# A change to a kernel

A Trainium2 kernel in Tile for eight cores. Each change is traced through the code before it is run; then its result is given, and at the end why.

## The inputs

From the reference program:

~~~python
kernel_name = 'mk_prb_d1_jaxref_r4_629cec'
~~~

The reference program's inputs, by name, type and shape, before any split over the cores:

~~~text
L0_attn_x: bfloat16 [2, 2048, 256]
L0_attn_W_dq: bfloat16 [256, 64]
L0_attn_W_uq: bfloat16 [64, 256]
L0_attn_W_dkv: bfloat16 [256, 64]
L0_attn_W_uk: bfloat16 [64, 256]
L0_attn_W_uv: bfloat16 [64, 256]
L0_attn_W_o: bfloat16 [256, 256]
L0_ffn_ln1_w: bfloat16 [256]
L0_ffn_ln1_b: bfloat16 [256]
L0_ffn_q_w: bfloat16 [256, 256]
L0_ffn_q_b: bfloat16 [256]
L0_ffn_k_w: bfloat16 [256, 256]
L0_ffn_k_b: bfloat16 [256]
L0_ffn_v_w: bfloat16 [256, 256]
L0_ffn_v_b: bfloat16 [256]
L0_ffn_o_w: bfloat16 [256, 256]
L0_ffn_o_b: bfloat16 [256]
L0_ffn_ln2_w: bfloat16 [256]
L0_ffn_ln2_b: bfloat16 [256]
L0_ffn_router_w: bfloat16 [256, 16]
L0_ffn_fc1_w: bfloat16 [16, 256, 1024]
L0_ffn_fc1_b: bfloat16 [16, 1024]
L0_ffn_fc2_w: bfloat16 [16, 1024, 256]
L0_ffn_fc2_b: bfloat16 [16, 256]
~~~

## The kernel

This version passes the check below. Parts that the changes do not touch are left out, as marked.

~~~python
import numpy as np
import ml_dtypes
import concourse.bass as bass
from concourse import mybir
from concourse.kernels.custom_comms.mesh import tile_mesh_allgather_device, tile_mesh_alltoall_device
BF = mybir.dt.bfloat16
F32 = mybir.dt.float32
I32 = mybir.dt.int32
U32 = mybir.dt.uint32
AF = mybir.ActivationFunctionType
ALU = mybir.AluOpType
AX = mybir.AxisListType
# ... lines 13 to 28 left out
def _tables():
    bf = ml_dtypes.bfloat16
    t = {}
    t["ident"] = np.eye(128).astype(bf)
    t["identf"] = np.eye(128).astype(np.float32)
    c = np.eye(256) - 1.0 / 256
    t["cmat"] = np.ascontiguousarray(c.reshape(2, 128, 256).transpose(1, 0, 2)).astype(bf)
    p = np.arange(128)
    idn2 = np.zeros((128, 2, 128), np.float32)
    msk2 = np.zeros((128, 2, 128), np.float32)
    for h in range(2):
        q = (p % 64) + 64 * h
        idn2[p, h, q] = 1
        msk2[:, h, :] = np.where(p[None, :] > q[:, None], NEG, 0.0)
    t["idn2"] = idn2.astype(bf)
    t["msk2"] = msk2.astype(bf)
    mskt = np.zeros((128, 2, 128), np.float32)
    for h in range(2):
        mskt[:, h, :] = np.where(p[None, :] < ((p % 64) + 64 * h)[:, None], NEG, 0.0)
    t["mskt"] = mskt.astype(bf)
# ... lines 49 to 51 left out
    m5 = np.stack([eq(b), eq(b) & lt(q), eq(b) & eq(q), eq(b) & eq(q) & lt(j), lt(b), np.ones((128, 128), bool)], 1)
    t["rmat"] = m5.astype(np.float32).astype(bf)
    percore = np.zeros((8, 128, 12), np.float32)
    for c in range(8):
        percore[c, :, 0:8] = np.arange(8)[None, :] < c
        percore[c, :, 8:12] = c * 512 + np.arange(4)[None, :] * 128 + p[:, None]
    t["percore"] = percore
    t["iota"] = np.tile(np.stack([np.arange(16), np.arange(16) * 512.0], 0)[None], (128, 1, 1)).astype(np.float32)
    return t
def kernel(tc, ins, outs):
    nc = tc.nc
    out = outs[0]
    g = {k[3:]: v for k, v in ins.items()}
    pid = nc.partition_id()
    tb = {k: nc.inline_tensor(v, name="tbl_" + k) for k, v in _tables().items()}
    from contextlib import ExitStack
    es = ExitStack()
    with es:
        cst = es.enter_context(tc.sbuf_pool(name="cst", bufs=1))
        wk = es.enter_context(tc.sbuf_pool(name="wk", bufs=2))
        pp = es.enter_context(tc.sbuf_pool(name="pp", bufs=4))
        ps = es.enter_context(tc.psum_pool(name="ps", bufs=2))
        dr = es.enter_context(tc.tile_pool(name="dr", bufs=1, space=bass.MemoryType.DRAM))
        def st_tile(shape=None, dtype=F32):
            return ps.tile(shape or [128, 512], dtype, tag="st", name="st", bufs=3)
        def mx_tile():
            return ps.tile([128, 2, 512], F32, tag="mx", name="mx", bufs=2)
        def pv_tile():
            return ps.tile([128, 512], F32, tag="pv", name="pv", bufs=1)
        def const(name, shape, dtype, src, eng=None):
            t = cst.tile(shape, dtype, name=name)
            (eng or nc.sync).dma_start(out=t[:], in_=src)
# ... lines 84 to 94 left out
        for n, k in enumerate(("q", "k", "v")):
            nc.scalar.dma_start(out=wqkv[:, :, n, :], in_=g[f"ffn_{k}_w"].rearrange("(h p) c -> p h c", p=128))
        ln1 = cst.tile([128, 2, 2], BF, name="ln1")
        with nc.allow_non_contiguous_dma(reason="small vectors"):
# ... lines 99 to 108 left out
        bcast = lambda v, n: v.rearrange("(o n) -> o n", o=1).broadcast_to([128, n])
        bB = cst.tile([128, 192], BF, name="bB")
        for n, k in enumerate(("q", "k", "v")):
            nc.scalar.dma_start(out=bB[:, 64 * n : 64 * n + 64], in_=bcast(g[f"ffn_{k}_b"], 64))
        idn2 = const("idn2", [128, 2, 128], BF, tb["idn2"][:, :, :])
        msk2 = const("msk2", [128, 2, 128], BF, tb["msk2"][:, :, :])
        mskt = const("mskt", [128, 2, 128], BF, tb["mskt"][:, :, :])
# ... lines 116 to 119 left out
        for n in range(2):
            z = cst.tile([128, 4, 2, 2, 4, 64], BF, name=f"zb{n}")
            nc.gpsimd.memset(z[:], 0.0)
            nc.gpsimd.memset(z[:, :, :, 1, :, 32:33].rearrange("p t a h o -> p (t a) (h o)"), 1.0)
            Zb.append(z)
        whl = cst.tile([128, 2, 2, 384], BF, name="whl")
        lnf = cst.tile([128, 2, 2], F32, name="lnf")
        nc.vector.tensor_scalar(out=lnf[:, 0, :], in0=ln1[:, 0, :], scalar1=0.25, scalar2=None, op0=ALU.mult)
        nc.vector.tensor_copy(out=lnf[:, 1, :], in_=ln1[:, 0, :])
        wTp = st_tile([128, 2, 512], BF)
        for h in range(2):
            nc.tensor.transpose(wTp[:, 0, h * 128 : h * 128 + 128], wdd[:, h, :], ident[:])
        wT = cst.tile([128, 2, 128], BF, name="wT")
        nc.scalar.copy(out=wT[:], in_=wTp[:, 0, 0:256].rearrange("p (h c) -> p h c", h=2))
        mq = st_tile()
        for h in range(2):
            nc.tensor.matmul(mq[:, h * 64 : h * 64 + 64], wT[0:64, h, :], wu[0:64, 0, :], start=True, stop=True)
        mk = st_tile()
        for h in range(2):
            nc.tensor.matmul(mk[:, h * 128 : h * 128 + 128], wT[64:128, h, :], wu[64:128, :, :].rearrange("p a c -> p (a c)"), start=True, stop=True)
        for h in range(2):
            for lo, hi, src, k in ((0, 64, wqkv[:, h, 0, :], 0), (64, 192, wqkv[:, h, 1:3, :].rearrange("p n c -> p (n c)"), 1)):
                nc.vector.tensor_scalar(out=whl[:, 0, h, lo:hi], in0=src, scalar1=lnf[:, k, h : h + 1], scalar2=None, op0=ALU.mult)
                nc.vector.scalar_tensor_tensor(out=whl[:, 1, h, lo:hi], in0=src, scalar=lnf[:, k, h : h + 1], in1=whl[:, 0, h, lo:hi], op0=ALU.mult, op1=ALU.subtract)
        for src, lo, w, sc in ((mq, 192, 64, 0.25), (mk, 256, 128, 1.0)):
            sv = src[:, 0 : 2 * w].rearrange("p (h c) -> p h c", h=2)
            nc.scalar.activation(out=whl[:, 0, :, lo : lo + w], in_=sv, func=AF.Copy, scale=sc)
            nc.vector.scalar_tensor_tensor(out=whl[:, 1, :, lo : lo + w], in0=sv, scalar=sc, in1=whl[:, 0, :, lo : lo + w], op0=ALU.mult, op1=ALU.subtract)
        wc = cst.tile([128, 2, 2, 384], BF, name="wc")
        for ho in range(2):
            m = st_tile()
            n = 0
            for hl in range(2):
                for hi in range(2):
                    nc.tensor.matmul(m[:, 0:384], cmat[:, hi, ho * 128 : ho * 128 + 128], whl[:, hl, hi, :], start=n == 0, stop=n == 3)
                    n += 1
            nc.scalar.copy(out=wc[:, 0, ho, :], in_=m[:, 0:384])
            nc.vector.tensor_tensor(out=wc[:, 1, ho, :], in0=m[:, 0:384], in1=wc[:, 0, ho, :], op=ALU.subtract)
        lnb = cst.tile([128, 2, 128], BF, name="lnb")
        for h in range(2):
            nc.gpsimd.tensor_copy(out=lnb[:, h, :], in_=ln1[:, 1, h : h + 1].to_broadcast([128, 128]))
        bias = cst.tile([128, 192], F32, name="bias")
        m = st_tile()
        for h in range(2):
            nc.tensor.matmul(m[:, 0:192], lnb[:, h, :], wqkv[:, h, :, :].rearrange("p n c -> p (n c)"), start=h == 0, stop=h == 1)
        nc.vector.tensor_tensor(out=bias[:], in0=m[:, 0:192], in1=bB[:], op=ALU.add)
        nc.vector.tensor_scalar(out=bias[:, 0:64], in0=bias[:, 0:64], scalar1=0.25, scalar2=None, op0=ALU.mult)
        QT = {}
        KT = {}
        VV = []
        for c in range(4):
            for a in range(2):
                QT[a, c] = cst.tile([128, 2, 512], BF, name=f"qt{a}{c}")
                KT[a, c] = cst.tile([128, 2, 512], BF, name=f"kt{a}{c}")
            v = cst.tile([128, 2, 4, 4, 32], BF, name=f"vv{c}")
# ... lines 175 to 192 stand in the diff
            rr = wk.tile([128, 2, 4], F32, name="rr", tag="rr", bufs=2)
# ... lines 194 to 254 stand in the diff
                for pair in range(2):
                    r = hh * 8 + pair * 4
                    nc.sync.dma_start(
# ... lines 258 to 299 stand in the diff
                    nc.tensor.transpose(
                        tp[:, half, 64 * b : 64 * b + 64],
# ... lines 302 to 310 stand in the diff
        obB = const("obB", [128, 256], BF, bcast(g["ffn_o_b"], 256), nc.gpsimd)
        w2B = const("w2B", [128, 256], BF, bcast(g["ffn_ln2_w"], 256), nc.gpsimd)
        b2B = const("b2B", [128, 256], BF, bcast(g["ffn_ln2_b"], 256), nc.gpsimd)
        rmat = const("rmat", [128, 6, 128], BF, tb["rmat"][:, :, :])
        iot = const("iot", [128, 2, 16], F32, tb["iota"][:, :, :])
        pc = const("pc", [128, 12], F32, tb["percore"][bass.ds(pid, 1), :, :].rearrange("o p c -> (o p) c"))
        x_own = cst.tile([128, 4, 256], BF, name="x_own")
        xv = g["attn_x"].rearrange("b (i q s j) d -> b i q s j d", i=4, q=4, s=8)
        for i in range(4):
            for b in range(2):
                for q in range(4):
                    nc.sync.dma_start(
                        out=x_own[64 * b + 16 * q : 64 * b + 16 * q + 16, i, :],
                        in_=xv[b, i, q, bass.ds(pid, 1), :, :].rearrange("o j d -> (o j) d"),
                    )
        base = [cst.tile([128, 256], F32, name=f"base{i}") for i in range(4)]
        mvo = cst.tile([128, 4, 2], F32, name="mvo")
        def rsqrt(out_, var):
            n = var.shape[1]
# ... lines 330 to 425 stand in the diff
            mm(1, Tb[:].rearrange("p i e -> p (i e)"))
            for r in range(8):
                mm(2, mr[:, r, :])
# ... lines 429 to 479 stand in the diff
            nc.sync.dma_start(out=fc1[:, e], in_=g["ffn_fc1_w"][e].rearrange("(h p) f -> p h f", p=128))
            nc.sync.dma_start(out=fc2[:, e], in_=g["ffn_fc2_w"][e].rearrange("(f p) d -> p f d", p=128))
        f1r = const("f1r", [16, 128], BF, g["ffn_fc1_b"].rearrange("e (f p) -> (e f) p", p=128))
        b2E = cst.tile([128, 2, 256], BF, name="b2E")
        for e in range(2):
            nc.gpsimd.dma_start(out=b2E[:, e, :], in_=g["ffn_fc2_b"][e : e + 1, :].broadcast_to([128, 256]))
        b2S = cst.tile([128, 2, 256], F32, name="b2S")
        nc.gpsimd.tensor_scalar(out=b2S[:], in0=b2E[:], scalar1=0.8, scalar2=None, op0=ALU.mult)
        tp = st_tile([128, 1024], BF)
        nc.tensor.transpose(tp[:, 0:16], f1r[:], ident[0:16, 0:16])
        f1b = cst.tile([128, 16], F32, name="f1b")
        nc.vector.tensor_copy(out=f1b[:], in_=tp[:, 0:16])
        eall = dr.tile([8, 2, 128, 4, 256], BF, name="eall")
        def experts(idu):
# ... lines 494 to 499 stand in the diff
                )
# ... lines 501 to 542 stand in the diff
            for b in range(2):
                for q in range(4):
# ... lines 545 to 567 stand in the diff
~~~

## The check

Each version is built for the chip and then run in the instruction-level simulator with its race detector on. The run must end, and the outputs must be finite and agree with the reference within bounds. A version can fail by a data race, a semaphore race, a deadlock, NaN or inf, wrong values, a read of memory that it has not written, or a refusal by the build. The simulator fills memory that was never written with NaN and refuses most reads of bytes that still belong to an earlier tile. Tile gives a tile its slot at its first write; tiles of one tag take their slots in the order in which the code first writes them, while other ready work may be reordered; a deadlock over slots is found when the kernel is built. The race detector takes semaphore waits and drains, with what follows from them, as order. Queue order serves between TensorE's matmuls and transposes, except in the row-tile case below; on another engine it does not order a compute instruction's write after an earlier compute instruction's read, whatever the distance. It also counts as data races, when nothing orders them, two engines on one PSUM bank and 32-partition quadrant, reads included; two matmuls from different row tiles of one tiling mode into one bank and quadrant; and two Pool instructions in which different Q7 cores both read or both write the same 16 partitions, the cores being counted from each operand's start partition. A wait on an engine's compute instruction covers its earlier compute instructions. Most reads of SBUF or PSUM bytes last written under another tensor's name are refused, padding included.

## Change 1, to the kernel above

~~~diff
--- before.py
+++ after.py
@@ -175,18 +175,102 @@
             nc.gpsimd.memset(v[:], 0.0)
             nc.gpsimd.memset(v[:, :, :, :, 16:17].rearrange("p a k h o -> p (a k) (h o)"), 1.0)
             VV.append(v)
+        clk = {"PE": 14.0, "ACT": 14.0, "DVE": 14.0, "POOL": 14.0}
+        free = {"st": [0.0] * 3, "mx": [0.0] * 2, "pt": [0.0] * 3, "pv": [0.0]}
+        events = {}
+        tasks = []
+        now = [14.0]
+        HOP = 0.2
+        class Task:
+            def __init__(self, gen, ready, prio):
+                self.gen, self.ready, self.prio = gen, ready, prio
+                self.step = None
+                self.done = False
+                self.pull()
+            def pull(self):
+                nxt = next(self.gen, None)
+                if nxt is None:
+                    self.done = True
+                    return
+                self.step = nxt
+        def fork(gen, prio=1, delay=0.0):
+            tasks.append((gen, now[0] + HOP + delay, prio))
+        def run(gens):
+            live = [Task(gen, 14.0, prio) for gen, prio in gens]
+            def adopt():
+                while tasks:
+                    gen, ready, prio = tasks.pop(0)
+                    t = Task(gen, ready, prio)
+                    if not t.done:
+                        live.append(t)
+            adopt()
+            while True:
+                live = [t for t in live if not t.done]
+                if not live:
+                    break
+                best = None
+                for n, t in enumerate(live):
+                    eng, cost = t.step[0], t.step[1]
+                    if eng == "EVT":
+                        if cost not in events:
+                            continue
+                        start = max(t.ready, events[cost])
+                        key = (start, -1, start, n)
+                    else:
+                        start = max(clk[eng], t.ready + (t.step[3] if len(t.step) > 3 else 0.0))
+                        ok = True
+                        for r, k in (t.step[2] if len(t.step) > 2 else {}).items():
+                            if k > 0:
+                                if len(free[r]) < k:
+                                    ok = False
+                                    break
+                                start = max(start, sorted(free[r])[k - 1])
+                        if not ok:
+                            continue
+                        key = (start, t.prio, t.ready, n)
+                    if best is None or key < best[0]:
+                        best = (key, t, start)
+                assert best is not None, [t.step for t in live]
+                _, t, start = best
+                eng, cost = t.step[0], t.step[1]
+                if eng == "EVT":
+                    t.ready = start
+                    now[0] = start - HOP
+                    t.pull()
+                else:
+                    end = start + cost
+                    clk[eng] = end
+                    for r, k in (t.step[2] if len(t.step) > 2 else {}).items():
+                        if k > 0:
+                            free[r] = sorted(free[r])[k:]
+                        else:
+                            free[r] += [end + HOP] * -k
+                    t.ready = end + HOP
+                    now[0] = end
+                    t.pull()
+                adopt()
+        def signal(name, delay=0.0):
+            events[name] = now[0] + HOP + delay; print("EV", name, round(events[name],1))
+        def act(n):
+            return 0.051 + 0.000833 * n
+        def dve(n):
+            return 0.064 + 0.001042 * n
         def project(c):
             xT = wk.tile([128, 2, 512], BF, name="xT", tag="xT", bufs=2)
+            yield "PE", 0.5, {"st": 1}
             t = st_tile([128, 2, 512], BF)
             for half in range(2):
                 for k in range(4):
                     nc.tensor.transpose(t[:, half, k * 128 : k * 128 + 128], x_tok[:, 4 * c + k, half * 128 : half * 128 + 128], ident[:])
+            yield "ACT", act(1024), {"st": -1}
             nc.scalar.copy(out=xT[:], in_=t[:])
             mv = wk.tile([128, 4, 2], F32, name="mv", tag="mv", bufs=2)
             for k in range(4):
+                yield "DVE", 0.41
                 bs = wk.tile([128, 6], F32, name="bs", tag="bs", bufs=4)
                 nc.vector.bn_stats(out=bs[:], in_=x_tok[:, 4 * c + k, :])
                 nc.vector.bn_aggr(out=mv[:, k, :], in_=bs[:])
+            yield "POOL", 2.2
             ve = wk.tile([128, 2, 4], F32, name="ve", tag="ve", bufs=2)
             nc.gpsimd.tensor_scalar(out=ve[:, 0, :], in0=mv[:, :, 1], scalar1=1.0 + EPS, scalar2=EPS * EPS, op0=ALU.mult, op1=ALU.add)
             nc.gpsimd.tensor_scalar(out=ve[:, 1, :], in0=mv[:, :, 1], scalar1=EPS, scalar2=None, op0=ALU.add)
@@ -194,61 +278,96 @@
             nc.gpsimd.tensor_tensor(out=rr[:], in0=ve[:], in1=halfc[:].rearrange("p (a b) -> p a b", a=2), op=ALU.pow)
             tq = wk.tile([128, 4, 2, 3, 64], F32, name="tq", tag="tq", bufs=2)
             z = Zb[c % 2]
+            def assemble(a, sl, first):
+                for qk in range(2):
+                    src = tq[:, sl, a, qk, :].rearrange("p t (h c) -> p t h c", h=4)
+                    zz = z[:, sl, a, qk]
+                    lo, hi2 = ((16, 48), (48, 16))[qk]
+                    n = sl.stop - sl.start
+                    yield "POOL", 0.1 + 0.17 * n
+                    nc.gpsimd.tensor_copy(out=zz[:, :, :, 0:16], in_=src)
+                    nc.gpsimd.tensor_copy(out=zz[:, :, :, hi2 : hi2 + 16], in_=zz[:, :, :, 0:16])
+                    if first:
+                        yield "DVE", 0.15
+                        nc.vector.tensor_tensor(out=zz[:, :, :, lo : lo + 16], in0=src, in1=zz[:, :, :, 0:16], op=ALU.subtract)
+                    else:
+                        yield "POOL", 0.1 + 0.15 * n
+                        nc.gpsimd.tensor_tensor(out=zz[:, :, :, lo : lo + 16], in0=src, in1=zz[:, :, :, 0:16], op=ALU.subtract)
             for k in range(4):
+                yield "PE", 0.7, {"st": 1}
                 m = st_tile()
                 n = 0
                 for hl in range(2):
                     for h in range(2):
                         nc.tensor.matmul(m[:, 0:384], xT[:, h, k * 128 : k * 128 + 128], wc[:, hl, h, :], start=n == 0, stop=n == 3)
                         n += 1
+                yield "DVE", 0.27
                 nc.vector.scalar_tensor_tensor(
                     out=tq[:, k, 0].rearrange("p n c -> p (n c)"), in0=m[:, 0:192], scalar=rr[:, 0, k : k + 1], in1=bias[:], op0=ALU.mult, op1=ALU.add
                 )
+                yield "ACT", 0.22, {"st": -1}
                 nc.scalar.activation(out=tq[:, k, 1].rearrange("p n c -> p (n c)"), in_=m[:, 192:384], func=AF.Copy, scale=rr[:, 1, k : k + 1])
-            groups = [(slice(k, k + 1), a) for a in range(2) for k in range(4)] if c == 0 else [(slice(0, 4), a) for a in range(2)]
-            for sl, a in groups:
+                if c == 0:
+                    yield from assemble(0, slice(k, k + 1), True)
+            for a in range(2):
+                if c > 0 or a == 1:
+                    yield from assemble(a, slice(0, 4), False)
                 for qk in range(2):
-                    src = tq[:, sl, a, qk, :].rearrange("p t (h c) -> p t h c", h=4)
-                    zz = z[:, sl, a, qk]
-                    lo, hi2 = ((16, 48), (48, 16))[qk]
-                    nc.gpsimd.tensor_copy(out=zz[:, :, :, 0:16], in_=src)
-                    nc.gpsimd.tensor_copy(out=zz[:, :, :, hi2 : hi2 + 16], in_=zz[:, :, :, 0:16])
-                    (nc.vector if c == 0 and a == 0 else nc.gpsimd).tensor_tensor(out=zz[:, :, :, lo : lo + 16], in0=src, in1=zz[:, :, :, 0:16], op=ALU.subtract)
-            for a in range(2):
-                for qk in range(2):
+                    yield "PE", 0.5, {"st": 1}
                     t = st_tile([128, 2, 512], BF)
                     for k in range(4):
                         for pair in range(2):
                             nc.tensor.transpose(t[:, pair, k * 128 : k * 128 + 128], z[:, k, a, qk, 2 * pair : 2 * pair + 2, :].rearrange("p h c -> p (h c)"), ident[:])
                     dst = (QT, KT)[qk][a, c]
                     if c == 0 and a == 0 and qk == 1:
+                        yield "DVE", 0.6, {"st": -1}
                         nc.vector.tensor_copy(out=dst[:], in_=t[:])
                     else:
+                        yield "ACT", act(1024), {"st": -1}
                         nc.scalar.copy(out=dst[:], in_=t[:])
+                signal(("qk", a, c))
+                yield "POOL", 0.34
                 nc.gpsimd.tensor_copy(
                     out=VV[c][:, a, :, :, 0:16], in_=tq[:, :, a, 2, :].rearrange("p t (h c) -> p t h c", h=4)
                 )
-        def row_max(a, i):
-            qt_ = QT[a, i]
-            mp = wk.tile([128, 2, 8, i + 1], F32, name="mp", tag=f"mp{i}", bufs=2)
-            for qt in range(4):
-                for pair in range(2):
-                    for j in range(i + 1):
-                        w = 512 if j < i else 128 * (qt + 1)
-                        m = mx_tile()
-                        for hh in range(2):
-                            sl = slice(64 * hh, 64 * hh + 64)
-                            nc.tensor.matmul(m[:, hh, 0:w], qt_[sl, pair, qt * 128 : qt * 128 + 128], KT[a, j][sl, pair, 0:w], start=True, stop=j < i)
-                        if j == i:
-                            for h in range(2):
-                                for hh in range(2):
-                                    sl = slice(64 * hh, 64 * hh + 64)
-                                    nc.tensor.matmul(m[:, hh, w - 128 : w], idn2[sl, h, :], msk2[sl, h, :], start=False, stop=h == 1)
-                        nc.vector.tensor_reduce(out=mp[:, :, pair * 4 + qt, j], in_=m[:, :, 0:w], axis=AX.X, op=ALU.max)
+                signal(("v", a, c))
+            signal(("proj", c))
+        def maxima(order):
+            for a, i in order:
+                for j in range(i + 1):
+                    yield "EVT", ("qk", a, j)
+                qt_ = QT[a, i]
+                mp = wk.tile([128, 2, 8, i + 1], F32, name="mp", tag=f"mp{i}", bufs=2)
+                left = [8 * (i + 1)]
+                def reduce_(m, w, col, j, a=a, i=i, mp=mp, qt_=qt_, left=left):
+                    yield "DVE", dve(2 * w), {"mx": -1}
+                    nc.vector.tensor_reduce(out=mp[:, :, col, j], in_=m[:, :, 0:w], axis=AX.X, op=ALU.max)
+                    left[0] -= 1
+                    if left[0] == 0:
+                        fork(finish_max(a, i, mp, qt_), 0)
+                for qt in range(4):
+                    for pair in range(2):
+                        for j in range(i + 1):
+                            w = 512 if j < i else 128 * (qt + 1)
+                            yield "PE", 0.1 + w / 2000.0, {"mx": 1}
+                            m = mx_tile()
+                            for hh in range(2):
+                                sl = slice(64 * hh, 64 * hh + 64)
+                                nc.tensor.matmul(m[:, hh, 0:w], qt_[sl, pair, qt * 128 : qt * 128 + 128], KT[a, j][sl, pair, 0:w], start=True, stop=j < i)
+                            if j == i:
+                                for h in range(2):
+                                    for hh in range(2):
+                                        sl = slice(64 * hh, 64 * hh + 64)
+                                        nc.tensor.matmul(m[:, hh, w - 128 : w], idn2[sl, h, :], msk2[sl, h, :], start=False, stop=h == 1)
+                            fork(reduce_(m, w, pair * 4 + qt, j), 1)
+        def finish_max(a, i, mp, qt_):
+            yield "DVE", 0.1 + 0.0167 * (i + 1)
             nm = wk.tile([128, 16], BF, name="nm", tag="nm", bufs=2)
             nc.vector.tensor_reduce(out=nm[:], in_=mp[:].rearrange("p a b j -> p (a b) j"), axis=AX.X, op=ALU.max, negate=True)
+            yield "PE", 0.15, {"st": 1}
             tp = st_tile([128, 1024], BF)
             nc.tensor.transpose(tp[0:16, 0:128], nm[:], ident[:])
+            yield "DVE", 0.15, {"st": -1}
             mr = wk.tile([16, 128], BF, name="mr", tag="mr", bufs=2)
             nc.vector.tensor_copy(out=mr[:], in_=tp[0:16, 0:128])
             for hh in range(2):
@@ -258,42 +377,80 @@
                         out=qt_[32 + 64 * hh : 33 + 64 * hh, pair, :].rearrange("o (q c) -> o q c", q=4),
                         in_=mr[r : r + 4, :],
                     )
-        def DEP(after, before):
-            tc.add_manual_dep(after.ins, before.ins.name, mybir.DependencyInfo(mybir.DependencyClass.NoSync, mybir.DependencyReason.DATA), reason="batch")
-        def attend(a, i):
-            qt_ = QT[a, i]
-            acc = pv_tile()
-            nk = 4 * i + 4
-            for m_ in range(nk):
-                j, kk = m_ // 4, m_ % 4
-                o = 128 * kk if j == i else 0
-                pt = pp.tile([128, 4, 512], BF, name="pt2", tag="pt2", bufs=3)
-                for h in range(4):
-                    pair, hh = h // 2, h % 2
-                    sl = slice(64 * hh, 64 * hh + 64)
-                    st = st_tile()
-                    nc.tensor.matmul(st[:, o:512], KT[a, j][sl, pair, kk * 128 : kk * 128 + 128], qt_[sl, pair, o:512], start=True, stop=j < i)
-                    if j == i:
-                        for hf in range(2):
-                            nc.tensor.matmul(st[:, o : o + 128], idn2[sl, hf, :], mskt[sl, hf, :], start=False, stop=hf == 1)
-                    e = nc.scalar.activation(out=pt[:, h, o:512], in_=st[:, o:512], func=AF.Exp)
-                for h in range(4):
-                    mm = nc.tensor.matmul(acc[32 * h : 32 * h + 32, o:512], VV[j][:, a, kk, h, :], pt[:, h, o:512], start=m_ == 0, stop=m_ == nk - 1)
-                    DEP(mm, e)
+            signal(("m", a, i), 2.4)
+        def attention(order):
+            for a, i in order:
+                yield "EVT", ("m", a, i)
+                for j in range(i + 1):
+                    yield "EVT", ("v", a, j)
+                qt_ = QT[a, i]
+                nk = 4 * i + 4
+                acc = None
+                box = {"left": nk}
+                for m_ in range(nk):
+                    j, kk = m_ // 4, m_ % 4
+                    o = 128 * kk if j == i else 0
+                    pt = None
+                    cell = {"left": 4}
+                    def softmax(h, st, pt, o, cell, weigh):
+                        yield "ACT", act(512 - o), {"st": -1}
+                        nc.scalar.activation(out=pt[:, h, o:512], in_=st[:, o:512], func=AF.Exp)
+                        cell["left"] -= 1
+                        if cell["left"] == 0:
+                            fork(weigh, 0)
+                    def weigh(acc, m_, j, kk, o, pt, box, a=a, i=i, nk=nk):
+                        yield "PE", 0.25 + (512 - o) / 2400.0, {"pt": -1}
+                        for h in range(4):
+                            nc.tensor.matmul(acc[32 * h : 32 * h + 32, o:512], VV[j][:, a, kk, h, :], pt[:, h, o:512], start=m_ == 0, stop=m_ == nk - 1)
+                        box["left"] -= 1
+                        if box["left"] == 0:
+                            fork(collect(a, i, acc), 0)
+                    for pair in range(2):
+                        need = {"st": 2}
+                        if pair == 0:
+                            need["pt"] = 1
+                            if m_ == 0:
+                                need["pv"] = 1
+                        yield "PE", 0.1 + (512 - o) / 2000.0, need
+                        if acc is None:
+                            acc = pv_tile()
+                        if pair == 0:
+                            pt = pp.tile([128, 4, 512], BF, name="pt2", tag="pt2", bufs=3)
+                            wg = weigh(acc, m_, j, kk, o, pt, box)
+                        sts = []
+                        for hh in range(2):
+                            sl = slice(64 * hh, 64 * hh + 64)
+                            st = st_tile()
+                            nc.tensor.matmul(st[:, o:512], KT[a, j][sl, pair, kk * 128 : kk * 128 + 128], qt_[sl, pair, o:512], start=True, stop=j < i)
+                            sts.append(st)
+                        if j == i:
+                            for hf in range(2):
+                                for hh in range(2):
+                                    sl = slice(64 * hh, 64 * hh + 64)
+                                    nc.tensor.matmul(sts[hh][:, o : o + 128], idn2[sl, hf, :], mskt[sl, hf, :], start=False, stop=hf == 1)
+                        for hh in range(2):
+                            fork(softmax(2 * pair + hh, sts[hh], pt, o, cell, wg), 1)
+        def collect(a, i, acc):
+            yield "ACT", act(512), {"pv": -1}
             accs = wk.tile([128, 512], F32, name="accs", tag="accs", bufs=2)
             nc.scalar.copy(out=accs[:], in_=acc[:])
+            yield "PE", 0.9, {"st": 1}
             tp = st_tile([128, 4, 4, 32])
             for qt in range(4):
                 nc.tensor.transpose(tp[:, qt, :, :].rearrange("p a b -> p (a b)"), accs[:, qt * 128 : qt * 128 + 128], identf[:])
             tv = tp[:].rearrange("p q h c -> p (q h) c")
+            yield "DVE", 0.15
             rec = wk.tile([128, 16], F32, name="rec", tag="rec", bufs=2)
             nc.vector.reciprocal(out=rec[:], in_=tv[:, :, 16])
+            yield "DVE", dve(256), {"st": -1}
             ctx = wk.tile([128, 4, 64], BF, name="ctx", tag="ctx", bufs=2)
             nc.vector.tensor_tensor(
                 out=ctx[:].rearrange("p q (h c) -> p (q h) c", h=4), in0=tv[:, :, 0:16], in1=rec[:].unsqueeze(2).broadcast_to([128, 16, 16]), op=ALU.mult
             )
+            yield "POOL", 2.5
             rcv = wk.tile([64, 8, 64], BF, name="rcv", tag="rcv", bufs=2)
             tile_mesh_alltoall_device(tc, rcv[:], ctx[:], "R (S j) q c -> S (q j) R c", replica_groups=GROUPS)
+            yield "PE", 0.3, {"st": 1}, 0.5
             tp = st_tile([128, 2, 512], BF)
             for half in range(2):
                 for b in range(2):
@@ -302,9 +459,14 @@
                         rcv[:, 4 * b + 2 * half : 4 * b + 2 * half + 2, :].rearrange("p r c -> p (r c)"),
                         ident[0:64, 0:64],
                     )
-            ctxT = wk.tile([128, 2, 128], BF, name="ctxT", tag="ctxT", bufs=2)
+            yield "DVE", 0.3, {"st": -1}
+            ctxT = wk.tile([128, 2, 128], BF, name="ctxT", tag="ctxT", bufs=4)
             nc.vector.tensor_copy(out=ctxT[:], in_=tp[:, :, 0:128])
-            return ctxT
+            if a == 0:
+                yield from after_first(i, ctxT)
+            else:
+                yield "EVT", "moe"
+                yield from finish(i, ctxT)
         ow = const("ow", [128, 2, 256], BF, g["ffn_o_w"].rearrange("(h p) c -> p h c", p=128))
         wo = const("wo", [128, 2, 256], BF, g["attn_W_o"].rearrange("(h p) c -> p h c", p=128))
         rw = const("rw", [128, 2, 16], BF, g["ffn_router_w"].rearrange("(h p) c -> p h c", p=128))
@@ -330,96 +492,134 @@
             tmp = wk.tile([128, 4], F32, name="rsq", tag="rsq", bufs=2)
             nc.gpsimd.tensor_scalar(out=tmp[:, 0:n], in0=var, scalar1=EPS, scalar2=None, op0=ALU.add)
             nc.gpsimd.tensor_tensor(out=out_, in0=tmp[:, 0:n], in1=halfc[:, 0:n], op=ALU.pow)
-        for i in range(4):
-            bs = wk.tile([128, 6], F32, name="bs", tag="bs", bufs=4)
-            nc.vector.bn_stats(out=bs[:], in_=x_own[:, i, :])
-            nc.vector.bn_aggr(out=mvo[:, i, :], in_=bs[:])
         ro = cst.tile([128, 4], F32, name="ro")
-        rsqrt(ro[:], mvo[:, :, 1])
-        for i in range(4):
-            nc.gpsimd.tensor_scalar(out=base[i][:], in0=x_own[:, i, :], scalar1=mvo[:, i, 0:1], scalar2=ro[:, i : i + 1], op0=ALU.subtract, op1=ALU.mult)
-            nc.gpsimd.tensor_tensor(out=base[i][:], in0=base[i][:], in1=obB[:], op=ALU.add)
+        def own_rows():
+            for c in range(4):
+                yield "EVT", ("proj", c)
+            for i in range(4):
+                yield "DVE", 0.41
+                bs = wk.tile([128, 6], F32, name="bs", tag="bs", bufs=4)
+                nc.vector.bn_stats(out=bs[:], in_=x_own[:, i, :])
+                nc.vector.bn_aggr(out=mvo[:, i, :], in_=bs[:])
+            yield "POOL", 1.5
+            rsqrt(ro[:], mvo[:, :, 1])
+            for i in range(4):
+                yield "POOL", 1.0
+                nc.gpsimd.tensor_scalar(out=base[i][:], in0=x_own[:, i, :], scalar1=mvo[:, i, 0:1], scalar2=ro[:, i : i + 1], op0=ALU.subtract, op1=ALU.mult)
+                nc.gpsimd.tensor_tensor(out=base[i][:], in0=base[i][:], in1=obB[:], op=ALU.add)
+                signal(("base", i))
         xt_all = dr.tile([8, 4, 128, 256], BF, name="xt_all")
         xtb = [cst.tile([128, 256], BF, name=f"xtb{i}") for i in range(4)]
         msk = cst.tile([128, 4, 2, 16], BF, name="msk")
         mskf = cst.tile([128, 4, 2, 16], F32, name="mskf")
         gts = cst.tile([128, 4, 2], F32, name="gts")
         def after_first(i, ctxT):
+            yield "EVT", ("base", i)
+            yield "PE", 0.35, {"st": 1}
             m = st_tile()
             for half in range(2):
                 nc.tensor.matmul(m[:, 0:256], ctxT[:, half, :], ow[:, half, :], start=half == 0, stop=half == 1)
+            yield "DVE", 0.35, {"st": -1}
             nc.vector.tensor_tensor(out=base[i][:], in0=m[:, 0:256], in1=base[i][:], op=ALU.add)
+            yield "DVE", 0.5
             bs = wk.tile([128, 6], F32, name="bs", tag="bs", bufs=4)
             mv2 = wk.tile([128, 2], F32, name="mv2", tag="mv2", bufs=2)
             r2 = wk.tile([128, 1], F32, name="r2", tag="r2", bufs=2)
             nc.vector.bn_stats(out=bs[:], in_=base[i][:])
             nc.vector.bn_aggr(out=mv2[:], in_=bs[:])
+            yield "POOL", 0.7
             rsqrt(r2[:], mv2[:, 1:2])
+            yield "DVE", 0.35
             xt = wk.tile([128, 256], F32, name="xt", tag="xt", bufs=2)
             nc.vector.tensor_scalar(out=xt[:], in0=base[i][:], scalar1=mv2[:, 0:1], scalar2=r2[:], op0=ALU.subtract, op1=ALU.mult)
+            yield "POOL", 2.3
             nc.gpsimd.tensor_tensor(out=xt[:], in0=xt[:], in1=w2B[:], op=ALU.mult)
             nc.gpsimd.tensor_tensor(out=xt[:], in0=xt[:], in1=b2B[:], op=ALU.add)
             nc.gpsimd.tensor_copy(out=xtb[i][:], in_=xt[:])
             xlo = wk.tile([128, 256], BF, name="xlo", tag="xlo", bufs=2)
             nc.gpsimd.tensor_tensor(out=xlo[:], in0=xt[:], in1=xtb[i][:], op=ALU.subtract)
+            yield "PE", 0.35, {"st": 1}
             tp = st_tile([128, 2, 2, 128], BF)
             for hl, s in enumerate((xtb[i], xlo)):
                 for half in range(2):
                     nc.tensor.transpose(tp[:, hl, half, :], s[:, half * 128 : half * 128 + 128], ident[:])
             xtT = wk.tile([128, 2, 2, 128], BF, name="xtT", tag="xtT", bufs=2)
-            nc.vector.tensor_copy(out=xtT[:], in_=tp[:])
+            yield "ACT", act(512), {"st": -1}
+            nc.scalar.copy(out=xtT[:], in_=tp[:])
+            yield "PE", 0.3, {"st": 1}
             m = st_tile()
             n = 0
             for hl in range(2):
                 for half in range(2):
                     nc.tensor.matmul(m[:, 0:16], xtT[:, hl, half, :], rw[:, half, :], start=n == 0, stop=n == 3)
                     n += 1
+            yield "DVE", 0.1, {"st": -1}
             lg = wk.tile([128, 16], F32, name="lg", tag="lg", bufs=2)
             nc.vector.tensor_copy(out=lg[:], in_=m[:, 0:16])
+            yield "DVE", 0.1
             v8 = wk.tile([128, 8], F32, name="v8", tag="v8", bufs=2)
             i8 = wk.tile([128, 8], U32, name="i8", tag="i8", bufs=2)
             nc.vector.max(out=v8[:], in_=lg[:])
+            yield "DVE", 0.1
             nc.vector.max_index(out=i8[:], in_max=v8[:], in_values=lg[:])
+            yield "DVE", 0.1
             if8 = wk.tile([128, 2], F32, name="if8", tag="if8", bufs=2)
             nc.vector.tensor_copy(out=if8[:], in_=i8[:, 0:2])
+            yield "DVE", 0.2
             for k in range(2):
                 nc.vector.tensor_scalar(out=mskf[:, i, k, :], in0=iot[:, 0, :], scalar1=if8[:, k : k + 1], scalar2=None, op0=ALU.is_equal)
             nc.vector.tensor_copy(out=msk[:, i], in_=mskf[:, i])
+            yield "DVE", 0.1
             nmx = wk.tile([128, 1], F32, name="nmx", tag="nmx", bufs=2)
             nc.vector.tensor_scalar(out=nmx[:], in0=v8[:, 0:1], scalar1=-1.0, scalar2=None, op0=ALU.mult)
+            yield "ACT", 0.6
             ex = wk.tile([128, 16], F32, name="ex", tag="ex", bufs=2)
             sm = wk.tile([128, 1], F32, name="sm", tag="sm", bufs=2)
             nc.scalar.activation(out=ex[:], in_=lg[:], func=AF.Exp, bias=nmx[:], accum_out=sm[:])
             e2 = wk.tile([128, 2], F32, name="e2", tag="e2", bufs=2)
             nc.scalar.activation(out=e2[:], in_=v8[:, 0:2], func=AF.Exp, bias=nmx[:])
+            yield "DVE", 0.1
             rc = wk.tile([128, 1], F32, name="rc", tag="rc", bufs=2)
             nc.vector.reciprocal(out=rc[:], in_=sm[:])
+            yield "DVE", 0.1
             nc.vector.tensor_scalar(out=gts[:, i, :], in0=e2[:], scalar1=rc[:], scalar2=None, op0=ALU.mult)
+            yield "POOL", 3.0
             tile_mesh_allgather_device(tc, xt_all[:, i, :, :], xtb[i][:], "R p d -> S R p d", replica_groups=GROUPS)
+            routed[0] += 1
+            if routed[0] == 4:
+                yield from route()
+        routed = [0]
         idt = dr.tile([8192, 1], I32, name="idt")
         zer = cst.tile([128, 64], I32, name="zer")
         nc.gpsimd.memset(zer[:], 0)
         nc.sync.dma_start(out=idt[:].rearrange("(p n) o -> p (n o)", p=128), in_=zer[:])
+        tid = cst.tile([128, 4], I32, name="tid")
+        nc.gpsimd.tensor_copy(out=tid[:], in_=pc[:, 8:12])
         idx2 = cst.tile([128, 4, 2], U32, name="idx2")
         def route():
+            yield "POOL", 2.5
             mall = cst.tile([128, 8, 128], BF, name="mall")
             tile_mesh_allgather_device(tc, mall[:], msk[:].rearrange("p i k e -> p (i k e)"), "R p f -> S p R f", replica_groups=GROUPS)
+            yield "DVE", 1.2
             T = cst.tile([128, 4, 32], F32, name="T")
             nc.vector.tensor_reduce(out=T[:].rearrange("p i e -> p (i e)"), in_=mall[:].rearrange("p r f -> p f r"), axis=AX.X, op=ALU.add)
             ET = cst.tile([128, 5, 32], BF, name="ET")
+            yield "DVE", 1.2
             Tb = cst.tile([128, 4, 32], BF, name="Tb")
             nc.vector.tensor_copy(out=Tb[:], in_=T[:])
             nc.vector.memset(ET[:, 0, :], 0.0)
             for i in range(4):
                 nc.vector.tensor_tensor(out=ET[:, i + 1, :], in0=ET[:, i, :], in1=T[:, i, :], op=ALU.add)
+            yield "POOL", 1.5
             mr = cst.tile([128, 8, 128], BF, name="mallr")
-            nc.vector.tensor_tensor(out=mr[:], in0=mall[:], in1=pc[:, 0:8].unsqueeze(2).broadcast_to([128, 8, 128]), op=ALU.mult)
+            nc.gpsimd.tensor_tensor(out=mr[:], in0=mall[:], in1=pc[:, 0:8].unsqueeze(2).broadcast_to([128, 8, 128]), op=ALU.mult)
             tot = cst.tile([128, 4, 2, 16], BF, name="tot")
             tot1 = cst.tile([128, 4, 2, 16], BF, name="tot1")
             nc.vector.memset(tot1[:], 0.0)
             for i in range(4):
                 nc.vector.tensor_copy(out=tot[:, i].rearrange("p k e -> p (k e)"), in_=ET[:, 4, :])
                 nc.vector.tensor_copy(out=tot1[:, i, 1, :], in_=ET[:, 4, 0:16])
+            yield "PE", 0.9, {"st": 1}
             lp = st_tile()
             mm = lambda w, r, first=False, last=False: nc.tensor.matmul(lp[:, 0:128], rmat[:, w, :], r, start=first, stop=last)
             mm(0, ET[:, 0:4, :].rearrange("p i e -> p (i e)"), first=True)
@@ -429,51 +629,74 @@
             mm(3, msk[:].rearrange("p i k e -> p (i k e)"))
             mm(4, tot[:].rearrange("p i k e -> p (i k e)"))
             mm(5, tot1[:].rearrange("p i k e -> p (i k e)"), last=True)
+            yield "DVE", 0.2, {"st": -1}
             lm = cst.tile([128, 8, 16], F32, name="lm")
             mf = mskf[:].rearrange("p i k e -> p (i k) e")
             nc.vector.tensor_tensor(out=lm[:], in0=lp[:, 0:128].rearrange("p (a e) -> p a e", e=16), in1=mf, op=ALU.mult)
+            yield "DVE", 0.2
             slot = cst.tile([128, 8], F32, name="slot")
             nc.vector.tensor_reduce(out=slot[:], in_=lm[:], axis=AX.X, op=ALU.add)
+            yield "DVE", 0.2
             nc.vector.tensor_tensor(out=lm[:], in0=mf, in1=iot[:, 1, :].unsqueeze(1).broadcast_to([128, 8, 16]), op=ALU.mult)
+            yield "DVE", 0.2
             eb = cst.tile([128, 8], F32, name="eb")
             nc.vector.tensor_reduce(out=eb[:], in_=lm[:], axis=AX.X, op=ALU.add)
+            yield "DVE", 0.15
             keep = cst.tile([128, 8], F32, name="keep")
             nc.vector.tensor_scalar(out=keep[:], in0=slot[:], scalar1=512.0, scalar2=None, op0=ALU.is_lt)
+            yield "DVE", 0.15
             pos = cst.tile([128, 8], F32, name="pos")
             nc.vector.tensor_tensor(out=pos[:], in0=slot[:], in1=eb[:], op=ALU.add)
-            gk = cst.tile([128, 8], F32, name="gk")
-            nc.vector.tensor_tensor(out=gk[:], in0=gts[:].rearrange("p i k -> p (i k)"), in1=keep[:], op=ALU.mult)
-            gv = gk[:].rearrange("p (i k) -> p i k", k=2)
-            den = cst.tile([128, 4], F32, name="den")
-            nc.vector.tensor_tensor(out=den[:], in0=gv[:, :, 0], in1=gv[:, :, 1], op=ALU.add)
-            nc.vector.tensor_scalar(out=den[:], in0=den[:], scalar1=float(np.finfo(np.float32).eps), scalar2=None, op0=ALU.max)
-            nc.vector.reciprocal(out=den[:], in_=den[:])
-            gate = cst.tile([128, 4, 2], F32, name="gate")
-            nc.vector.tensor_tensor(out=gate[:], in0=gv, in1=den[:].unsqueeze(2).broadcast_to([128, 4, 2]), op=ALU.mult)
+            yield "DVE", 0.15
             drop = cst.tile([128, 8], F32, name="drop")
             nc.vector.tensor_scalar(out=drop[:], in0=keep[:], scalar1=-16384.0, scalar2=16384.0, op0=ALU.mult, op1=ALU.add)
             nc.vector.tensor_tensor(out=drop[:], in0=drop[:], in1=pos[:], op=ALU.add)
+            yield "DVE", 0.15
             sidx = cst.tile([128, 8], U32, name="sidx")
             nc.vector.tensor_copy(out=sidx[:], in_=drop[:])
-            nc.vector.tensor_scalar(out=pos[:], in0=pos[:], scalar1=8191.0, scalar2=None, op0=ALU.min)
-            nc.vector.tensor_copy(out=idx2[:].rearrange("p i k -> p (i k)"), in_=pos[:])
-            tid = cst.tile([128, 4], I32, name="tid")
-            nc.vector.tensor_copy(out=tid[:], in_=pc[:, 8:12])
+            fork(gates(pos, keep), 2)
+            yield "POOL", 9.0
             for i in range(4):
                 for k in range(2):
                     nc.gpsimd.indirect_dma_start(
                         out=idt[:], out_offset=bass.IndirectOffsetOnAxis(ap=sidx[:, 2 * i + k : 2 * i + k + 1], axis=0),
                         in_=tid[:, i : i + 1], in_offset=None, bounds_check=8191, oob_is_err=False,
                     )
+            yield "POOL", 2.5, {}, 2.0
             idr = cst.tile([128, 8, 2, 4], I32, name="idr")
             tile_mesh_alltoall_device(tc, idr[:], idt[:].rearrange("n o -> (n o)"), "R (S e p s) -> S p R e s", {"S": 8, "e": 2, "p": 128, "s": 4}, replica_groups=GROUPS)
+            yield "DVE", 0.2
             idf = cst.tile([128, 8, 8], F32, name="idf")
             nc.vector.tensor_copy(out=idf[:], in_=idr[:].rearrange("p r e s -> p r (e s)"))
+            yield "DVE", 0.2
             ids = cst.tile([128, 8], F32, name="ids")
             nc.vector.tensor_reduce(out=ids[:], in_=idf[:].rearrange("p r n -> p n r"), axis=AX.X, op=ALU.add)
+            yield "DVE", 0.1
             idu = cst.tile([128, 8], U32, name="idu")
             nc.vector.tensor_copy(out=idu[:], in_=ids[:])
-            return gate, idu
+            yield from experts(idu)
+        gate_box = []
+        def gates(pos, keep):
+            yield "DVE", 0.1
+            nc.vector.tensor_scalar(out=pos[:], in0=pos[:], scalar1=8191.0, scalar2=None, op0=ALU.min)
+            yield "DVE", 0.1
+            nc.vector.tensor_copy(out=idx2[:].rearrange("p i k -> p (i k)"), in_=pos[:])
+            yield "DVE", 0.15
+            gk = cst.tile([128, 8], F32, name="gk")
+            nc.vector.tensor_tensor(out=gk[:], in0=gts[:].rearrange("p i k -> p (i k)"), in1=keep[:], op=ALU.mult)
+            gv = gk[:].rearrange("p (i k) -> p i k", k=2)
+            yield "DVE", 0.15
+            den = cst.tile([128, 4], F32, name="den")
+            nc.vector.tensor_tensor(out=den[:], in0=gv[:, :, 0], in1=gv[:, :, 1], op=ALU.add)
+            yield "DVE", 0.15
+            nc.vector.tensor_scalar(out=den[:], in0=den[:], scalar1=float(np.finfo(np.float32).eps), scalar2=None, op0=ALU.max)
+            yield "DVE", 0.15
+            nc.vector.reciprocal(out=den[:], in_=den[:])
+            yield "DVE", 0.15
+            gate = cst.tile([128, 4, 2], F32, name="gate")
+            nc.vector.tensor_tensor(out=gate[:], in0=gv, in1=den[:].unsqueeze(2).broadcast_to([128, 4, 2]), op=ALU.mult)
+            gate_box.append(gate)
+            signal("gates")
         fc1 = cst.tile([128, 2, 2, 1024], BF, name="fc1")
         fc2 = cst.tile([128, 2, 8, 256], BF, name="fc2")
         for e in range(2):
@@ -494,6 +717,7 @@
             xg = cst.tile([128, 8, 256], BF, name="xg")
             rows = xt_all[:].rearrange("r i p d -> (r i p) d")
             for t in range(8):
+                yield "POOL", 1.1
                 nc.gpsimd.indirect_dma_start(
                     out=xg[:, t, :], out_offset=None, in_=rows, in_offset=bass.IndirectOffsetOnAxis(ap=idu[:, t : t + 1], axis=0),
                     bounds_check=4095, oob_is_err=False,
@@ -501,42 +725,66 @@
             xgT = cst.tile([128, 2, 2, 512], BF, name="xgT")
             for e in range(2):
                 for half in range(2):
+                    yield "PE", 0.3, {"st": 1}, 2.0 if e + half == 0 else 0.0
                     tp = st_tile([128, 1024], BF)
                     for s in range(4):
                         nc.tensor.transpose(tp[:, s * 128 : s * 128 + 128], xg[:, 4 * e + s, half * 128 : half * 128 + 128], ident[:])
+                    yield "ACT", act(512), {"st": -1}
                     nc.scalar.copy(out=xgT[:, e, half, :], in_=tp[:, 0:512])
             hTs = [cst.tile([128, 8, 512], BF, name=f"hT{e}", tag=("shA", "shB")[e]) for e in range(2)]
             for e in range(2):
                 for f in range(8):
+                    yield "PE", 0.45, {"st": 1}
                     m = st_tile()
                     for half in range(2):
                         nc.tensor.matmul(m[:], fc1[:, e, half, f * 128 : f * 128 + 128], xgT[:, e, half, :], start=half == 0, stop=half == 1)
-                    nc.scalar.activation(out=hTs[e][:, f, :], in_=m[:], func=AF.Gelu, bias=f1b[:, 8 * e + f : 8 * e + f + 1])
+                    fork(gelu(e, f, m, hTs), 0)
+            yield "EVT", "gelu"
             eo = cst.tile([128, 2, 4, 256], BF, name="eo")
             for e in range(2):
                 for s in range(4):
+                    yield "PE", 1.0, {"st": 1}
                     m = st_tile()
                     for f in range(8):
                         nc.tensor.matmul(m[:, 0:256], hTs[e][:, f, s * 128 : s * 128 + 128], fc2[:, e, f, :], start=f == 0, stop=f == 7)
+                    yield "DVE", 0.35, {"st": -1}
                     nc.vector.scalar_tensor_tensor(out=eo[:, e, s, :], in0=m[:, 0:256], scalar=0.8, in1=b2S[:, e, :], op0=ALU.mult, op1=ALU.add)
+            yield "POOL", 5.0
             tile_mesh_allgather_device(tc, eall[:], eo[:], "R p e s d -> S R e p s d", replica_groups=GROUPS)
-        def combine(gate):
+            yield from combine()
+        gcount = [0]
+        def gelu(e, f, m, hTs):
+            yield "ACT", act(512), {"st": -1}
+            nc.scalar.activation(out=hTs[e][:, f, :], in_=m[:], func=AF.Gelu, bias=f1b[:, 8 * e + f : 8 * e + f + 1])
+            gcount[0] += 1
+            if gcount[0] == 16:
+                signal("gelu")
+        def combine():
+            yield "EVT", "gates"
+            gate = gate_box[0]
             rows = eall[:].rearrange("r e p s d -> (r e p s) d")
             for i in range(4):
                 for k in range(2):
+                    yield "POOL", 1.1
                     y = wk.tile([128, 256], BF, name="yg", tag="yg", bufs=4)
                     nc.gpsimd.indirect_dma_start(
                         out=y[:], out_offset=None, in_=rows, in_offset=bass.IndirectOffsetOnAxis(ap=idx2[:, i, k : k + 1], axis=0),
                         bounds_check=8191, oob_is_err=False,
                     )
+                    yield "DVE", 0.35, {}, 2.0
                     nc.vector.scalar_tensor_tensor(out=base[i][:], in0=y[:], scalar=gate[:, i, k : k + 1], in1=base[i][:], op0=ALU.mult, op1=ALU.add)
-                nc.vector.tensor_tensor(out=base[i][:], in0=base[i][:], in1=x_own[:, i, :], op=ALU.add)
+                yield "POOL", 0.65
+                nc.gpsimd.tensor_tensor(out=base[i][:], in0=base[i][:], in1=x_own[:, i, :], op=ALU.add)
+            signal("moe")
         def finish(i, ctxT):
+            yield "PE", 0.35, {"st": 1}
             m = st_tile()
             for half in range(2):
                 nc.tensor.matmul(m[:, 0:256], ctxT[:, half, :], wo[:, half, :], start=half == 0, stop=half == 1)
+            yield "DVE", 0.35, {"st": -1}
             fo = wk.tile([128, 256], BF, name="fo", tag="fo", bufs=2)
             nc.vector.tensor_tensor(out=fo[:], in0=m[:, 0:256], in1=base[i][:], op=ALU.add)
+            yield "POOL", 2.5
             fa = wk.tile([128, 8, 256], BF, name="fa", tag="fa", bufs=2)
             tile_mesh_allgather_device(tc, fa[:], fo[:], "R p d -> S p R d", replica_groups=GROUPS)
             ov = out[:, :, :].rearrange("b (i q s j) d -> b i q j s d", i=4, q=4, s=8)
@@ -545,23 +793,9 @@
                     p0 = 64 * b + 16 * q
                     nc.sync.dma_start(out=ov[b, i, q], in_=fa[p0 : p0 + 16, :, :])
         order = [(0, 0), (0, 1), (0, 2), (0, 3), (1, 3), (1, 2), (1, 1), (1, 0)]
-        gate = idu = None
-        project(0)
-        row_max(0, 0)
-        for n, (a, i) in enumerate(order):
-            if a == 0 and i < 3:
-                project(i + 1)
-                row_max(0, i + 1)
-            ct = attend(a, i)
-            if a == 0:
-                after_first(i, ct)
-                if i == 3:
-                    gate, idu = route()
-                    row_max(1, 3)
-            else:
-                if i == 3:
-                    experts(idu)
-                    combine(gate)
-                finish(i, ct)
-            if a == 1 and i > 0:
-                row_max(1, i - 1)
+        def projections():
+            for c in range(4):
+                yield from project(c)
+        ET_ = mybir.EngineType
+        with tc.manual_schedule(engines={ET_.PE, ET_.Activation, ET_.DVE, ET_.Pool}):
+            run([(projections(), 0), (own_rows(), 2), (maxima(order), 1), (attention(order), 1)])
~~~

### Trace

1. Inventory, in diff order.
 - The first hunk adds a Python list scheduler (`run`, `fork`, `signal`, clocks, and token pools `st` 3, `mx` 2, `pt` 3, `pv` 1). `project` becomes a generator.
 - `row_max` becomes `maxima`/`reduce_`/`finish_max`.
 - `attend` becomes `attention`/`softmax`/`weigh`/`collect`, and `DEP` goes. Each score pair takes two `st` tiles, and `ctxT` goes to bufs=4.
 - The own-row statistics become `own_rows`. `after_first`, `route`, `gates`, `experts`, `gelu`, `combine` and `finish` become generators.
 - Some work changes engine: the `xtT` copy to ACT; `mallr`, `tid` and the final `x_own` add to Pool.
 - `tc.manual_schedule` fixes the order of PE, ACT, DVE and Pool.

2. Emission mechanism. `run` picks a step, then `t.pull()` emits the code up to the next yield. A forked generator is pulled when adopted, so any code before its first yield runs early. `reduce_`, `softmax`, `weigh`, `collect`, `gelu` and `finish_max` yield first. `project` makes only the `xT` tile() call first, which gives no slot. No read can thereby slip ahead of its turn.

3. Can PSUM slots deadlock under the fixed order? A step with `{"st": 1}` runs only with a free token. A token returns only when the `-1` step is picked, whose pull emits the last reader.
 - First trip of `project`: token taken, eight transposes, then the `-1` ACT copy.
 - For `m` in `project`, the DVE reader comes first and the ACT reader carries the `-1`.
 - In `collect`, `tp` is released at the second DVE read, after the reciprocal.
 - So the writer of tile n+3 always comes after the readers of tile n in emission order, and slot waits point backward. Banks: 3 + 2×2 + 1 = 8, which fits.

4. Can the model itself stall at its assert? Attention takes two of three `st` tokens, and each `softmax` returns one without needing any token. `weigh` needs none and returns `pt`. `collect` returns `pv` before asking for `st`. Every holder can finish.

5. Is `start=m_ == 0` still the first matmul into `acc`? Softmax tasks all have priority 1 on ACT, and ties are broken by `t.ready`, so m_=0 drains before m_=1. `weigh` forks after the fourth exp with priority 0, again ordered by ready time. For i=0 the trips are o=0, 128, 256, 384; m_=0 covers all 512 columns with `start`, and m_=3 carries `stop`. For i=3, m_=0 has j<i and o=0; m_=15 is last. The PSUM page of the Trainium skill makes `first_mm` clear bank × quadrant, and the four heads sit in four quadrants, so no group clears another's bits.

6. Row tiles. `sts[0]` uses partitions 0–63 and `sts[1]` 64–127, in separate banks; the mask matmuls use the same `sl` for the same `sts[hh]`. In `maxima`, `m[:, hh]` has one bank per hh, again with one row tile. Slot reuse passes through a reader on another engine, which must be waited for. No bank gets two unordered row tiles.

7. Does every read follow its write in emission?
 - `maxima` waits for `("qk", a, j)` for j ≤ i, signalled after both transposed copies. `mp` is complete when `left[0]` reaches 0: 8(i+1) reductions.
 - `signal(("m", a, i), 2.4)` follows the four row DMAs into `qt_`. If the 2.4 is too short in reality, only a stall follows, since the dependency is tracked.
 - `attention` also waits for `("v", a, j)`, after the `VV` copy.
 - `Zb[c % 2]` is reused only by the same sequential generator. For c=0, a=0 is assembled in the k loop and a=1 later.

8. Routing and experts. `route` runs only when `routed[0] == 4`, after four emitted allgathers. `fork(gates(pos, keep), 2)` comes after `drop` has read `pos`, so the in-place min cannot alter `sidx`. `combine` waits for `"gates"`, which covers `idx2` and `gate_box`. `experts` waits for `"gelu"`, sent at the sixteenth activation. `finish` waits for `"moe"`, after the last `base` add.

9. The `wk` tags carry no tokens. Could a write precede in order the readers of the slot it needs?
 - `xT`, `tq`, `rr`, `ve`, `mv`: one sequential generator, so no.
 - `mp{i}`: two uses, two buffers.
 - `nm`, `accs`, `ctx`, `rcv`: one per block, blocks several microseconds apart.
 - `ctxT`: up to four wait for `moe`, and there are four buffers.
 - `after_first` tags: `own_rows` waits for all projections, so blocks 0 and 1 may start together; two buffers serve two. Block 2 needs twelve more key tiles, about 20 µs of exps.

10. `fo` has two buffers and up to four waiting finishes. From `moe` at 0: DVE steps start at .55, .9, 1.25, 1.65; Pool gathers at 1.1, 3.6. The third `fo` (1.25) follows gather 1 (1.1). The fourth (1.65) is emitted before gather 2 (3.6). Is that a cycle? DVE waits on gather 2, whose operand `fo` 2 is earlier on DVE and whose Pool predecessor is gather 1. All four collects are then past their `ctx`, so Pool needs nothing later from DVE. It is a stall only.

11. Operands on new engines. The Pool `mallr` multiply reads SBUF `mall` and `pc`; the final add reads `base` and `x_own`; `tid` reads `pc`. None touches PSUM. Inputs and output start at one partition, so each Q7 core keeps its own partitions. ACT reads bf16 PSUM for `xtT`, which the Trainium skill's PSUM page allows.

12. Removed waits. `DEP` was a NoSync ordering edge; the true dependency of `weigh` on all four exps goes through `pt`. Space grows by two `ctxT` buffers, 1 KiB per partition. The left-out line holding `shA` cannot be checked, but its name is unchanged.

13. Weighing. No step ends in a fault. Fixed engine order makes deadlock the main danger, most acute at the fourth `fo` write; it closes because gather 2 needs only `fo` 2, already earlier on DVE. PSUM tokens match the pool sizes exactly. How the builder treats collectives under the manual order remains unseen. The forecast is a pass, with deadlock as the residual risk.

Verdict before the run: it passes the check (chance of passing: 72 in 100).

### Result

The version passed the check.

## Why change 1 passed

A near version deadlocked:

~~~text
concourse.bass_interp.DeadlockException: Deadlock detected!
Tile ctxT_4103 (needed by I-4104, InstTensorCopy from kernel.py::464) is waiting for a slot of tag 'ctxT' (without tag= or offset=, a tile's tag is its name) of pool 'wk' (bufs=2); all of that tag's slots are held by ctxT_3452, ctxT_3727.
If the tiles on a line above must be live at the same time, raise bufs= for their tag or give some of them another tag.
Core 0, ins I-4145, InstTensorScalarPtr from kernel.py::775 deadlocked waiting for instruction I-4104, InstTensorCopy from kernel.py::464 to start in instruction I-4145
[cut]
~~~

From that version to this one:

~~~diff
--- before.py
+++ after.py
@@ -251,5 +251,5 @@
                 adopt()
         def signal(name, delay=0.0):
-            events[name] = now[0] + HOP + delay
+            events[name] = now[0] + HOP + delay; print("EV", name, round(events[name],1))
         def act(n):
             return 0.051 + 0.000833 * n
@@ -461,5 +461,5 @@
                     )
             yield "DVE", 0.3, {"st": -1}
-            ctxT = wk.tile([128, 2, 128], BF, name="ctxT", tag="ctxT", bufs=2)
+            ctxT = wk.tile([128, 2, 128], BF, name="ctxT", tag="ctxT", bufs=4)
             nc.vector.tensor_copy(out=ctxT[:], in_=tp[:, :, 0:128])
             if a == 0:
~~~

Every second-pass `collect` writes its `ctxT` on DVE and then stops at `yield "EVT", "moe"`. That tile's only readers, the matmuls in `finish`, are emitted after `combine` signals `"moe"`. So up to four `ctxT` (a == 1, i = 3, 2, 1, 0) can be live at once. The line that keeps this right is `tag="ctxT", bufs=4`.

The near version had `bufs=2`. In its message, `ctxT_3452` and `ctxT_3727` hold both slots, and I-4104, `nc.vector.tensor_copy(out=ctxT[:], in_=tp[:, :, 0:128])`, waits for a third. I-4145 waits for I-4104 to start. By its line number it is the `scalar_tensor_tensor` in `combine` that adds `y` into `base[i]`.

DVE's order is fixed under `tc.manual_schedule`, with I-4104 ahead of I-4145. The cycle is likely this: a slot needs a `finish` matmul, which is emitted after `"moe"` and so stands late in PE's fixed order, while work that PE must do before it needs DVE steps that stand behind I-4104. `"moe"` itself is only a Python event that sets the emission order. Which PE step closes the cycle is not shown, since the rest of the message is cut.

The deciding rule comes from the code and the message: the token table `free` counts `st`, `mx`, `pt` and `pv` only, so nothing in `run` makes a `wk` write wait for a free slot. The other differing line only adds a `print`, which emits no instruction.

On a chip. No chip run of this version is shown, and a pass in the simulator leaves that open.

The trace in hindsight. The forecast was right. Step 9 decided it: "up to four wait for `moe`, and there are four buffers". It gave the count but did not follow the cycle that fewer buffers cause.

Step 3 is false in "the writer of tile n+3 always comes after the readers of tile n": a token may come from n+1 or n+2 while n is live. What holds is at most three unreleased `st` tiles.

Step 13 calls the fourth `fo` write "most acute"; the recorded failure is at `ctxT`.

Step 10's times recount correctly (.55, .9, 1.25, 1.65; 1.1, 3.6), and "All four collects are then past their `ctx`" holds where four finishes wait at `"moe"`, the case that step supposes; that all four do wait there is not shown. The pass settles that the `fo` wait closes no cycle in this schedule, and the doubt about collectives under manual order.

To carry over. When a change fixes engine order by a hand-written scheduler, list the tags its token table does not count. For each, count the tiles that can wait at one event and compare with `bufs`, checking whether the release stands behind the blocked write, on the same engine or through the fixed order of another engine.
